# A change to a kernel

A Trainium2 kernel in raw Bass. Each change is traced through the code before it is run; then its result is given, and at the end why.

## The inputs

From the reference program:

~~~python
kernel_name = 'mk_conv_preact_d1_conv_nchw256_r4_c3fd2f'
_drawn_inputs = setup_inputs
def setup_inputs(seed: int=0):
    np.random.seed(seed)
    _w = jnp.asarray
    def _rec_inputs():
        import jax
        import jax.numpy as jnp
        _gk = jax.random.key(seed)
        x = -0.0001732 + 1 * jax.random.normal(jax.random.fold_in(_gk, 1), (8, 64, 48, 48), jnp.float32)
        return x
    x = _rec_inputs()
    def _L0_conv_setup():
        import jax, jax.numpy as jnp
        import numpy as np
        B, IN_C, OUT_C, K, S, H, W = (8, 64, 64, 3, 8, 48, 48)
        key = jax.random.key(seed)
        k1, k2, k3, k4, k5 = jax.random.split(key, 5)
        fan_in = IN_C * K * K
        return {'x': jax.random.normal(k1, (B, IN_C, H, W), jnp.float32), 'coupler_w': jax.random.normal(k2, (S, IN_C, 1, 1), jnp.float32) * 0.05, 'coupler_b': jax.random.normal(k3, (S,), jnp.float32) * 0.05, 'weight': jax.random.normal(k4, (OUT_C, IN_C, S, K, K), jnp.float32) * (1.0 / np.sqrt(fan_in)), 'bias': jax.random.normal(k5, (OUT_C,), jnp.float32) * 0.05}
    _L0_conv_all = _L0_conv_setup()
    _L0_conv_in = {k: v for k, v in _L0_conv_all.items() if k in ('coupler_w', 'coupler_b', 'weight', 'bias')}
    del _L0_conv_all
    return {'x': x, 'L0_conv_coupler_w': _L0_conv_in['coupler_w'], 'L0_conv_coupler_b': _L0_conv_in['coupler_b'], 'L0_conv_weight': _L0_conv_in['weight'], 'L0_conv_bias': _L0_conv_in['bias']}
def setup_inputs(seed=0):
    import zlib
    import numpy as np
    out = dict(_drawn_inputs(seed))
    spreads = {}
    factors = {'L0_conv_coupler_b': 3.982}
    for name, (base, spread) in spreads.items():
        noise = np.random.default_rng([zlib.crc32(name.encode()), seed]).standard_normal(out[name].shape)
        drawn = base * np.exp(spread * noise) if base else spread * noise
        out[name] = jnp.asarray(drawn.astype(out[name].dtype))
    for name, factor in factors.items():
        out[name] = (out[name] * factor).astype(out[name].dtype)
    return out
~~~

## The kernel

This version passes the check below. Parts that the changes do not touch are left out, as marked.

~~~python
from contextlib import ExitStack
from concourse import mybir
F32 = mybir.dt.float32
F16 = mybir.dt.float16
I32 = mybir.dt.int32
ALU = mybir.AluOpType
ACT = mybir.ActivationFunctionType
AX = mybir.AxisListType
P = 128
IMAGES, C, H, W = 8, 64, 48, 48
SETS, K = 8, 3
HW = H * W
ROUNDS = IMAGES // 2
PW = W // 2
PAIRS = H * PW
TPI = PAIRS // P
TILES = 2 * TPI
PADDED = (H + 2) * PW
N = SETS * C
POINTS = (1, 2, 0, 3)
NP = len(POINTS)
CHUNK = 384
CHUNKS = HW // CHUNK
LOADS = 3
EPS = 1e-5
# ... lines 26 to 45 stand in the diff
            return ctx.enter_context(nc.sbuf_tensor(name, shape, dt))
        def sem(name):
            return ctx.enter_context(nc.semaphore(name))
        w_raw = sb("w_raw", [P, K, K, N])
# ... lines 50 to 81 stand in the diff
        norm_scale = sb("norm_scale", [P, 1])
        v_pts = sb("v_pts", [P, NP, PAIRS])
        v_head = sb("v_head", [P, NP, PADDED], F16)
        v_tail = sb("v_tail", [P, NP, PADDED], F16)
        logit = sb("logit", [P, PIX, SETS])
        top = sb("top", [P, PIX])
        total = sb("total", [P, PIX])
        mix = sb("mix", [P, PIX, SETS])
        sel_next = sb("sel_next", [P, PIX * (SETS + 1)])
        sel_now = sb("sel_now", [P, PIX * (SETS + 1)])
        op = [sb(f"op{b}", [P, 2, NP, PADDED], F16) for b in range(2)]
        op_two = [sb(f"op_two{b}", [P, 2, PADDED], F16) for b in range(2)]
        m1_sb = sb("m1_sb", [P, LOOK, N])
        high = sb("high", [P, 2, SETS // 2, C])
        half = sb("half", [P, LOOK, 2, SETS // 2, C])
        quarter = sb("quarter", [P, 2, SETS // 4, C])
        mixed = sb("mixed", [P, 2, C])
        x_res = [sb(f"x_res{b}", [P, TPI, 2, C]) for b in range(2)]
        last_prod = sb("last_prod", [P, 2, SETS, C])
        last_quarter = sb("last_quarter", [P, 2, SETS // 4, C])
        last_mixed = sb("last_mixed", [P, 2, C])
        bias_part = sb("bias_part", [P, BIAS_TILES * 2, C])
        y_out = [sb(f"y_out{b}", [P, TPI, 2, C]) for b in range(2)]
        pair = [ctx.enter_context(nc.psum_tensor(f"pair{s}", [P, 2, N], F32)) for s in range(SETS_OF_BANKS)]
        side = ctx.enter_context(nc.psum_tensor("side", [P, N], F32))
        w_bank = ctx.enter_context(nc.psum_tensor("w_bank", [P, N], F32))
        logit_ps = side[:, 0:PIX * SETS]
# ... lines 109 to 126 stand in the diff
        x_ahead = sem("x_ahead")
# ... lines 128 to 136 stand in the diff
        logit_done = sem("logit_done")
        exp_done = sem("exp_done")
        sel_done = sem("sel_done")
        sel_copied = sem("sel_copied")
        ops_in = [[sem(f"ops_in{b}_{g}") for g in range(2)] for b in range(2)]
# ... lines 142 to 159 left out
        out_v = out.rearrange("(n b) t p k -> n b p t k", b=2)
        sel_now_parts, sel_next_parts = ((sel[:, 0:PIX * SETS].rearrange("p (q s) -> p q s", s=SETS),
                                          sel[:, PIX * SETS:PIX * (SETS + 1)]) for sel in (sel_now, sel_next))
# ... lines 163 to 177 stand in the diff
        block = ctx.enter_context(nc.Block())
        @block.sync
        def _(sp):
# ... lines 181 to 183 left out
            def fill_ops(b, g, m):
                lo, pts = C * b, slice(2 * g, 2 * g + 2)
                heads = v_head[lo:lo + C, pts, :]
                wait(h_done, m * NP + 2 * g + 2)
                sp.dma_start(op[b][0:C, :, pts, :], heads.unsqueeze(1).to_broadcast([C, 2, 2, PADDED])) \
                    .then_inc(ops_in[b][g], 16)
                sp.dma_start(op[b][C:P, 1, pts, 0:PAIRS], heads[:, :, PW:PW + PAIRS]).then_inc(ops_in[b][g], 16)
                if g == 0:
                    sp.dma_start(op_two[b][C:P, :, :], v_head[lo:lo + C, 1, :].unsqueeze(1).to_broadcast([C, 2, PADDED])) \
                        .then_inc(ops_in[b][g], 16)
                else:
                    sp.dma_start(op_two[b][0:C, :, :], heads).then_inc(ops_in[b][g], 16)
                wait(t_done, m * NP + 2 * g + 2)
                sp.dma_start(op[b][C:P, 0, pts, :], v_tail[lo:lo + C, pts, :]).then_inc(ops_in[b][g], 16)
# ... lines 198 to 203 left out
                wait(out_done, n * TILES + b * TPI + t1 + 1)
                sp.dma_start(out_v[n, b, :, t0:t1, :],
                             y_out[b][:, t0:t1, :, :].rearrange("p t a c -> p t (a c)")).then_inc(stored[b], 16)
# ... lines 207 to 216 stand in the diff
            def round_(n, more):
                wait(half_done, n * TILES + SETS_OF_BANKS)
# ... lines 219 to 223 left out
                if more:
# ... lines 225 to 241 left out
        def _(pe):
            def group_sums(m):
                if not isinstance(m, int) or m:
                    pe.wait_ge(prep, m * PREP_CHAIN)
                pe.wait_ge(prep, m * PREP_CHAIN + 2)
                nc.tensor.matmul(group_ps[:, 0:2], mean_mat[:, :], mean_var[:, :], start=True, stop=True)
                nc.tensor.matmul(group_ps[:, 2:3], diff_mat[:, :], mean_var[:, 0:1], start=True, stop=True) \
                    .then_inc(group_done, 1)
            def logits(m):
                pe.wait_ge(t_done, m * NP + 2)
                lg = logit_ps.rearrange("p (b t a s) -> p t a b s", b=2, t=TPI, a=2)
                for t in range(TPI):
# ... lines 254 to 278 stand in the diff
                pe.wait_ge(half_done, n * TILES + i + 1)
                point(b, a, t, pair[i % SETS_OF_BANKS][:, a, :], True, first).then_inc((m1_done, m2_done)[a], 1)
            def first_points(i, n):
                if i % TPI == 0:
                    pe.wait_ge(ops_in[i // TPI][0], (n + 1) * 16 * F_PARTS)
                for a in range(2):
                    first_point(i, a, n)
            def last_points(i, n):
                b, t, s = i // TPI, i % TPI, i % SETS_OF_BANKS
                if t == 0:
                    pe.wait_ge(ops_in[b][1], (n + 1) * 16 * F_PARTS)
# ... lines 290 to 292 left out
            def round_(n, more):
                for i in range(TILES):
# ... lines 295 to 297 left out
                    elif i >= TILES - 2 and more:
                        first_points(i + 2 - TILES, n + 1)
                    if more and i == 3:
                        group_sums(n + 1)
                    if more and i == 11:
                        logits(n + 1)
                if more:
                    first_points(2, n + 1)
# ... lines 306 to 321 stand in the diff
            for a in range(2):
                for i in range(2):
                    first_point(i, a, 0, i == 0)
            first_points(2, 0)
            with pe.Fori(0, ROUNDS - 1) as n:
                round_(n, True)
# ... lines 328 to 355 stand in the diff
                    act.wait_ge(m1_done, n * TILES + i + 1)
# ... lines 357 to 376 stand in the diff
            for b in range(2):
# ... lines 378 to 400 stand in the diff
            round_(ROUNDS - 2, True, False)
            round_(ROUNDS - 1, False, False)
        @block.vector
        def _(dve):
            def statistics(chunks):
                for k in chunks:
                    last = dve.bn_stats(stats[:, k, :], x_raw[:, k * CHUNK:(k + 1) * CHUNK])
                    if k == CHUNKS - 1:
                        last.then_inc(prep, 1)
            def aggregate(m):
                dve.wait_ge(prep, m * PREP_CHAIN + 1)
                dve.nop(nofuse=True)
# ... lines 413 to 436 stand in the diff
                                         cb_all[:, :].unsqueeze(1).to_broadcast([P, PIX, SETS]), ALU.mult, ALU.add) \
                    .then_inc(prep, 1)
            def maximum(m):
                dve.wait_ge(prep, m * PREP_CHAIN + 7)
                dve.tensor_reduce(top[:, :], logit[:, :, :], axis=AX.X, op=ALU.max).then_inc(prep, 1)
            def less_maximum(m):
                dve.wait_ge(prep, m * PREP_CHAIN + 8)
                dve.tensor_tensor(logit[:, :, :], logit[:, :, :], spread(top[:, :], SETS), ALU.subtract).then_inc(prep, 1)
            def add_up(m):
                dve.wait_ge(exp_done, m + 1)
                dve.tensor_reduce(total[:, :], mix[:, :, :], axis=AX.X, op=ALU.add).then_inc(prep, 1)
            def invert(m):
                dve.wait_ge(prep, m * PREP_CHAIN + 10)
                dve.reciprocal(total[:, :], total[:, :]).then_inc(prep, 1)
            def divide(m):
                dve.wait_ge(prep, m * PREP_CHAIN + 11)
                dve.tensor_tensor(logit[:, :, :], mix[:, :, :], spread(total[:, :], SETS), ALU.mult).then_inc(prep, 1)
            def add_up_again(m):
                dve.wait_ge(prep, m * PREP_CHAIN + 12)
                dve.tensor_reduce(top[:, :], logit[:, :, :], axis=AX.X, op=ALU.add).then_inc(prep, 1)
            def invert_again(m):
                dve.wait_ge(prep, m * PREP_CHAIN + 13)
                dve.reciprocal(top[:, :], top[:, :]).then_inc(prep, 1)
            def divide_again(m):
                dve.wait_ge(prep, m * PREP_CHAIN + 14)
                dve.tensor_tensor(mix[:, :, :], logit[:, :, :], spread(top[:, :], SETS), ALU.mult).then_inc(prep, 1)
            def selection(m, dst, signal):
                dve.wait_ge(prep, m * PREP_CHAIN + 15)
                dve.tensor_reduce(dst[1], mix[:, :, :], axis=AX.X, op=ALU.add).then_inc(prep, 1)
                dve.tensor_scalar(dst[0], mix[:, :, :], undo[:, 0:1], None, ALU.mult).then_inc(signal, 1)
            def seed(i, n, pixels=(0, 1)):
                plus, minus = (pair[i % SETS_OF_BANKS][:, a, :] for a in range(2))
                m1 = m1_sb[:, i % LOOK, :]
                if 0 in pixels:
                    dve.wait_ge(m2_done, n * TILES + i + 1)
                    dve.wait_ge(m1_copied, n * TILES + i + 1)
                    dve.tensor_tensor(plus, minus, m1, ALU.add).then_inc(seeded, 1)
                if 1 in pixels:
                    dve.tensor_tensor(minus, m1, minus, ALU.subtract).then_inc(seeded, 1)
# ... lines 476 to 479 left out
            def multiply(i, n):
                dve.wait_ge(half_done, n * TILES + i + SETS_OF_BANKS)
                dve.wait_ge(y_done, n * 2 * TILES + 2 * i + 2)
                dve.tensor_tensor(sets_of(i, 0), sets_of(i, 0), weights_of(i, 0), ALU.mult).then_inc(low_done, 1)
                dve.tensor_tensor(high[:, :, :, :], sets_of(i, SETS // 2), weights_of(i, SETS // 2), ALU.mult) \
                    .then_inc(high_done, 1)
            def halve(i, n):
# ... lines 487 to 489 left out
                dve.tensor_tensor(half[:, i % LOOK, :, :, :].rearrange("p a s c -> p a (s c)"),
                                  pair[i % SETS_OF_BANKS][:, :, 0:N // 2],
                                  high[:, :, :, :].rearrange("p a s c -> p a (s c)"), ALU.add).then_inc(half_done, 1)
            def last_tile(n):
# ... lines 494 to 499 left out
                def product(a):
                    dve.wait_ge(y_done, n * 2 * TILES + 2 * i + a + 1)
                    dve.tensor_tensor(last_prod[:, a, :, :],
                                      pair[i % SETS_OF_BANKS][:, a, :].rearrange("p (s c) -> p s c", c=C),
                                      spread(sel_w[:, 2 * i + a, :], C), ALU.mult).then_inc(last_steps[a], 1)
                def to_four(a):
                    dve.wait_ge(last_steps[a], 1)
                    dve.tensor_tensor(hf[:, a, :, :], last_prod[:, a, 0:SETS // 2, :],
                                      last_prod[:, a, SETS // 2:SETS, :], ALU.add).then_inc(last_steps[a], 1)
# ... lines 509 to 535 left out
            def round_(n, more):
                for i in range(TILES):
                    if i == 0:
                        dve.wait_ge(sel_copied, n + 1)
                    if i + 1 < TILES or more:
# ... lines 541 to 544 left out
                    if more and i == 0:
                        dve.wait_ge(x_ahead, (n + 1) * 16)
                        statistics(range(CHUNKS // 2))
                    if more and i == 1:
                        statistics(range(CHUNKS // 2, CHUNKS))
                    if more and i == 2:
                        aggregate(n + 1)
# ... lines 552 to 558 stand in the diff
                        less_maximum(n + 1)
                    if more and i == 14:
# ... lines 561 to 563 left out
                    if more and i == 15:
# ... lines 565 to 567 left out
                    if more and i == 16:
# ... lines 569 to 571 left out
                    elif more:
                        seed(i + 2 - TILES, n + 1)
                if more:
# ... lines 575 to 660 stand in the diff
            seed(1, 0, (1,))
            invert_again(0)
# ... lines 663 to 667 left out
        @block.gpsimd
        def _(pool):
# ... lines 670 to 693 stand in the diff
                t0, t1 = j * BIAS_TILES, (j + 1) * BIAS_TILES
                q0, q1 = 2 * (b * TPI + t0), 2 * (b * TPI + t1)
                pool.wait_ge(xb_done, done)
                pool.tensor_tensor(bias_part[:, :, :], bias_all[:, :].unsqueeze(1).to_broadcast([P, q1 - q0, C]),
                                   spread(sel_sum[:, q0:q1], C), ALU.mult).then_inc(bias_done, 1)
# ... lines 699 to 701 left out
                pool.tensor_tensor(xr, xr, bias_part[:, :, :], ALU.add).then_inc(xb_done, 1)
            def finish(i, n):
# ... lines 704 to 706 left out
                pool.tensor_tensor(quarter[:, :, :, :].rearrange("p a s c -> p a (s c)"),
                                   hf[:, :, 0:2, :].rearrange("p a s c -> p a (s c)"),
                                   hf[:, :, 2:4, :].rearrange("p a s c -> p a (s c)"), ALU.add).then_inc(half_used, 1)
                pool.wait_ge(half_used, n * TILES + i + 1 + LOOK)
                pool.tensor_tensor(mixed[:, :, :], quarter[:, :, 0, :], quarter[:, :, 1, :], ALU.add).then_inc(mixed_done, 1)
# ... lines 712 to 716 left out
                pool.tensor_tensor(y_out[b][:, t, :, :], mixed[:, :, :], x_res[b][:, t, :, :], ALU.add).then_inc(out_done, 1)
            def round_(n, more):
                input_and_bias(0, 0, n)
                for i in range(TILES):
# ... lines 721 to 726 left out
                    if more and i in POINTS_AT:
                        input_point(n + 1, POINTS_AT.index(i))
                    if more and i in TAILS_TILE:
                        input_tails(n + 1, TAILS_TILE.index(i))
            pool.memset(cw_pair[:, :, :], 0.0).then_inc(cleared, 1)
            pool.memset(minus_half[:, :], -0.5)
            pool.memset(ones[:, :], 1.0)
            for edge in (0, PW + PAIRS):
                pool.memset(v_head[:, :, edge:edge + PW], 0.0)
                last = pool.memset(v_tail[:, :, edge:edge + PW], 0.0)
            last.then_inc(ready, 1)
            pool.wait_ge(ready, 1)
            pool.memset(quarter[:, 0, 0, 0:1], 0.0).then_inc(half_used, LOOK)
# ... lines 740 to 766 stand in the diff
            round_(ROUNDS - 1, False)
def kernel(x, L0_conv_coupler_w, L0_conv_coupler_b, L0_conv_weight, L0_conv_bias):
    import numpy as np
    import concourse.bacc as bacc
    from concourse.bass_utils import run_bass_kernel_spmd
    x = np.asarray(x)
    x_pix = x.transpose(0, 2, 3, 1).reshape(IMAGES, TPI, P, 2 * C)
# ... lines 774 to 780 stand in the diff
        "weight": weight,
        "bias": np.asarray(L0_conv_bias),
        "coupler_w": np.asarray(L0_conv_coupler_w).reshape(SETS, C).T,
        "coupler_b": np.asarray(L0_conv_coupler_b),
        "matrices": matrices,
    }
    host = {name: np.ascontiguousarray(a) for name, a in host.items()}
# ... lines 788 to 793 left out
~~~

## The check

Each version is built for the chip and then run in the instruction-level simulator with its race detector on. The run must end, and the outputs must be finite and agree with the reference within bounds. A version can fail by a data race, a semaphore race, a deadlock, NaN or inf, wrong values, a read of memory that it has not written, or a refusal by the build. The simulator fills memory that was never written with NaN and refuses most reads of bytes that still belong to an earlier tile.

## Change 1, to the kernel above

~~~diff
--- before.py
+++ after.py
@@ -26,20 +26,22 @@
 X_SCALE = 512.0
 W_TOP = 2.0 ** 14
 TINY = 2.0 ** -100
-TAILS_AT = ((1, 3), (5, 5), (8, 10), (11, 13))
+W_TAILS_OF_POINT = ((3, 3), (5, 5), (7, 8), (9, 10))
 PIX = 2 * TILES
 LOOK = 2
 SETS_OF_BANKS = 3
 WARM = 8
-W_STEPS = 11
+W_STEPS = 8
 PREP_CHAIN = 16
 F_PARTS = 4
 BIAS_TILES = 3
 BIAS_PARTS = TPI // BIAS_TILES
 TAIL_PARTS = 2
-HEADS_AT = (9, 10, 13, 14)
-POINTS_AT = (6, 7, 10, 11)
-TAILS_TILE = (8, 9, 12, 13)
+POINTS_AT = (5, 6, 8, 9)
+HEADS_AT = (8, 9, 12, 13)
+TAILS_TILE = (7, 8, 11, 12)
+EDGES_AT = 10
+LOAD_AT = 14
 def program(nc, x, x_pix, weight, bias, coupler_w, coupler_b, matrices, out):
     with ExitStack() as ctx:
         def sb(name, shape, dt=F32):
@@ -50,32 +52,31 @@
         w_sum = sb("w_sum", [P, K, N])
         w_pts = sb("w_pts", [P, 2, K, N])
         w_head = sb("w_head", [P, NP, K, N], F16)
-        w_tail01 = sb("w_tail01", [P, NP, N], F16)
-        w_tail2 = sb("w_tail2", [P, NP, N], F16)
+        w_tail = sb("w_tail", [P, NP, 2, N], F16)
         w_max_part = sb("w_max_part", [P, K])
         w_max = sb("w_max", [P, 2])
-        w_pow2 = sb("w_pow2", [P, 2])
-        w_top = sb("w_top", [1, 2])
+        tiny = sb("tiny", [P, 2])
         magnitude = sb("magnitude", [P, 2])
         inverse = sb("inverse", [P, 2])
         scale = sb("scale", [P, 2])
         half_scale = sb("half_scale", [P, 2])
         minus_half_scale = sb("minus_half_scale", [P, 2])
         undo = sb("undo", [P, 2])
-        ones = sb("ones", [1, P])
+        ones = sb("ones", [P, P])
         ones_exp = sb("ones_exp", [1, 1])
         cw_pair = sb("cw_pair", [P, 2, SETS])
-        cw_pts = sb("cw_pts", [P, 2, 2, 2, 2 * SETS], F16)
+        cw_pts = sb("cw_pts", [P, 2, 3, 2 * SETS], F16)
         cb_all = sb("cb_all", [P, SETS])
         bias_all = sb("bias_all", [P, C])
-        mats = sb("mats", [P, 3, P])
-        mean_mat, diff_mat, ident = (mats[:, k, :] for k in range(3))
+        mats = sb("mats", [P, 2, P])
+        mean_mat, diff_mat = (mats[:, k, :] for k in range(2))
         minus_half = sb("minus_half", [P, 1])
         x_raw = sb("x_raw", [P, HW])
-        x_norm = sb("x_norm", [P, HW])
         stats = sb("stats", [P, CHUNKS, 6])
         mean_var = sb("mean_var", [P, 2])
-        group = sb("group", [P, 3])
+        mean = sb("mean", [P, 1])
+        twice_mean = sb("twice_mean", [P, 1])
+        shift = sb("shift", [P, 1])
         diff_sq = sb("diff_sq", [P, 1])
         var_eps = sb("var_eps", [P, 1])
         rstd = sb("rstd", [P, 1])
@@ -109,18 +110,19 @@
         group_ps = side[:, PIX * SETS:PIX * SETS + 3]
         mats_loaded = sem("mats_loaded")
         small_loaded = sem("small_loaded")
-        w_loaded = [sem(f"w_loaded{r}") for r in range(K)]
+        w_low = [sem(f"w_low{r}") for r in range(K)]
+        w_high = [sem(f"w_high{r}") for r in range(K)]
         ready = sem("ready")
         cleared = sem("cleared")
         w_bounds = sem("w_bounds")
         w_chain = sem("w_chain")
-        w_col = sem("w_col")
-        w_cast = sem("w_cast")
+        w_added = sem("w_added")
         w_sums = sem("w_sums")
         w_point1 = sem("w_point1")
         w_point2 = sem("w_point2")
-        w_heads = sem("w_heads")
+        w_heads = [sem(f"w_heads{k}") for k in range(NP)]
         w_tails = sem("w_tails")
+        w_minus = sem("w_minus")
         c_heads = sem("c_heads")
         c_tails = sem("c_tails")
         x_loaded = [sem(f"x_loaded{k}") for k in range(LOADS)]
@@ -128,9 +130,11 @@
         prep = sem("prep")
         group_done = sem("group_done")
         rstd_done = sem("rstd_done")
-        norm_done = sem("norm_done")
+        twice_done = sem("twice_done")
+        scale_ready = sem("scale_ready")
         v_done = sem("v_done")
-        late_points = sem("late_points")
+        v_first = [sem(f"v_first{k}") for k in range(NP)]
+        v_scaled = sem("v_scaled")
         edge_done = sem("edge_done")
         h_done = sem("h_done")
         t_done = sem("t_done")
@@ -163,15 +167,13 @@
         sel_w, sel_sum = sel_now_parts
         def spread(ap, n):
             return ap.unsqueeze(2).to_broadcast([P, ap.shape[1], n])
-        def v_count(m, k):
-            return k if isinstance(m, int) and m == 0 else m * NP - 2 + k
-        def point_operands(k):
-            even, odd = (x_norm[:, :].rearrange("p (q a) -> p q a", a=2)[:, :, a] for a in range(2))
-            e_rows, o_rows, v_rows = (v.rearrange("p (h w) -> p h w", w=PW) for v in (even, odd, v_pts[:, k, :]))
-            return ((v_pts[:, 0, :], even, odd),
-                    (v_pts[:, 1, :], odd, even),
-                    (v_rows[:, :, 1:PW], o_rows[:, :, 0:PW - 1], o_rows[:, :, 1:PW]),
-                    (v_rows[:, :, 0:PW - 1], e_rows[:, :, 1:PW], e_rows[:, :, 0:PW - 1]))[k]
+        def point_operands(k, rows=slice(0, H)):
+            even, odd = (x_raw[:, :].rearrange("p (h w a) -> p h w a", w=PW, a=2)[:, rows, :, a] for a in range(2))
+            v_rows = v_pts[:, k, :].rearrange("p (h w) -> p h w", w=PW)[:, rows, :]
+            return ((v_rows, even, odd),
+                    (v_rows, odd, even),
+                    (v_rows[:, :, 1:PW], odd[:, :, 0:PW - 1], odd[:, :, 1:PW]),
+                    (v_rows[:, :, 0:PW - 1], even[:, :, 1:PW], even[:, :, 0:PW - 1]))[k]
         def x_part(m, k):
             cols = slice(k * (HW // LOADS), (k + 1) * (HW // LOADS))
             return x_raw[:, cols], x_pair[m, :, cols]
@@ -207,10 +209,10 @@
             for k in range(LOADS):
                 sp.dma_start(*x_part(0, k)).then_inc(x_loaded[k], 16)
             sp.dma_start(mats[:, :, :], matrices).then_inc(mats_loaded, 16)
-            for r in range(K):
-                for half_p in range(2):
+            for half_p, loaded in ((0, w_low), (1, w_high)):
+                for r in range(K):
                     sp.dma_start(w_raw[C * half_p:C * half_p + C, r, :, :].rearrange("p b n -> p (b n)"),
-                                 weight[:, r, :]).then_inc(w_loaded[r], 16)
+                                 weight[:, r, :]).then_inc(loaded[r], 16)
             fill_ops(0, 0, 0)
             fill_ops(0, 1, 0)
             load_res(0, 0)
@@ -254,25 +256,27 @@
                     at = slice(PW + t * P, PW + (t + 1) * P)
                     parts = [(v, k, c) for k in range(2) for v, c in ((v_head, 0), (v_head, 1), (v_tail, 0))]
                     for n, (v, k, c) in enumerate(parts):
-                        last = nc.tensor.matmul(lg[:, t, :, :, :], v[:, k, at], cw_pts[:, k, c, :, :],
+                        last = nc.tensor.matmul(lg[:, t, :, :, :], v[:, k, at], cw_pts[:, c, 1 - k:3 - k, :],
                                                 start=n == 0, stop=n == len(parts) - 1)
                 last.then_inc(logit_done, 1)
             def point(b, j, t, dst, fresh, first=False):
                 at = t * P
-                if first:
-                    pe.wait_ge(w_heads, j + 1)
                 for r in range(K):
+                    if first and (j == 0 or r == 0):
+                        pe.wait_ge(w_heads[j], r + 1)
                     nc.tensor.matmul(dst, op[b][:, 0, j, at + r * PW:at + r * PW + P], w_head[:, j, r, :],
                                      start=fresh and r == 0, stop=False, skip_group_check=True)
                 if first:
-                    pe.wait_ge(w_tails, TAILS_AT[j][0])
+                    pe.wait_ge(w_tails, W_TAILS_OF_POINT[j][0])
+                    if j == 3:
+                        pe.wait_ge(w_minus, 1)
                 after = slice(at + 2 * PW, at + 2 * PW + P)
                 if j != 1:
-                    nc.tensor.matmul(dst, op[b][:, 0, j, after] if j == 0 else op_two[b][:, j - 2, after], w_tail2[:, j, :],
+                    nc.tensor.matmul(dst, op[b][:, 0, j, after] if j == 0 else op_two[b][:, j - 2, after], w_tail[:, j, 1, :],
                                      start=False, stop=False, skip_group_check=True)
                 if first:
-                    pe.wait_ge(w_tails, TAILS_AT[j][1])
-                return nc.tensor.matmul(dst, op[b][:, 1, j, at:at + P], w_tail01[:, j, :],
+                    pe.wait_ge(w_tails, W_TAILS_OF_POINT[j][1])
+                return nc.tensor.matmul(dst, op[b][:, 1, j, at:at + P], w_tail[:, j, 0, :],
                                         start=False, stop=True, skip_group_check=True)
             def first_point(i, a, n, first=False):
                 b, t = i // TPI, i % TPI
@@ -306,16 +310,13 @@
             pe.wait_ge(mats_loaded, 16)
             group_sums(0)
             pe.wait_ge(ready, 1)
-            pe.wait_ge(w_chain, 4)
-            for k in range(2):
-                last = nc.tensor.matmul(w_bank[0:1, k * P:(k + 1) * P], w_pow2[:, k:k + 1], ident[:, :], start=True, stop=True)
-            last.then_inc(w_col, 1)
-            pe.wait_ge(w_chain, 5)
-            nc.tensor.matmul(w_bank[:, 2 * P:2 * P + 2], ones[0:1, :], w_top[0:1, :], start=True, stop=True).then_inc(w_cast, 1)
+            pe.wait_ge(w_chain, 2)
+            nc.tensor.matmul(w_bank[:, 0:2], ones[:, :], tiny[:, :], start=True, stop=False)
+            nc.tensor.matmul(w_bank[:, 0:2], ones[:, :], w_max[:, :], start=False, stop=True).then_inc(w_added, 1)
             pe.wait_ge(h_done, 1)
-            pe.wait_ge(w_chain, 6)
+            pe.wait_ge(w_chain, 3)
             for k in range(WARM):
-                nc.tensor.matmul(w_bank[:, :], v_head[:, 0, 0:P], v_head[:, 0, 0:N], start=True, stop=True)
+                nc.tensor.matmul(w_bank[:, :], v_head[:, 1, 0:P], v_head[:, 1, 0:N], start=True, stop=True)
             pe.wait_ge(c_tails, 1)
             logits(0)
             pe.wait_ge(ops_in[0][0], 16 * F_PARTS)
@@ -328,28 +329,47 @@
             round_(ROUNDS - 1, False)
         @block.scalar
         def _(act):
-            def input_heads(m, k, first=False):
-                if first and k >= 2:
-                    act.wait_ge(late_points, k - 1)
-                else:
-                    act.wait_ge(v_done, v_count(m, k + 1))
+            def edge(m, k):
+                v_rows = v_pts[:, k, :].rearrange("p (h w) -> p h w", w=PW)
+                x_rows = x_raw[:, :].rearrange("p (h w a) -> p h w a", w=PW, a=2)
+                col, a = ((0, 1), (PW - 1, 0))[k - 2]
+                act.activation(v_rows[:, :, col:col + 1], x_rows[:, :, col:col + 1, a], ACT.Identity,
+                               bias=mean[:, 0:1], scale=-1.0).then_inc(edge_done, 1)
+            def edges(m):
+                act.wait_ge(scale_ready, m + 1)
+                act.wait_ge(t_done, m * NP)
+                for k in range(2, NP):
+                    edge(m, k)
+            def scaled_point(m, k):
+                act.wait_ge(scale_ready, m + 1)
+                act.wait_ge(v_done, (m - 1) * NP + k + 1)
                 if k >= 2:
-                    v_rows = v_pts[:, k, :].rearrange("p (h w) -> p h w", w=PW)
-                    x_rows = x_norm[:, :].rearrange("p (h w a) -> p h w a", w=PW, a=2)
-                    col, a = ((0, 1), (PW - 1, 0))[k - 2]
-                    act.activation(v_rows[:, :, col:col + 1], x_rows[:, :, col:col + 1, a], ACT.Copy, scale=-1.0) \
-                        .then_inc(edge_done, 1)
                     act.wait_ge(edge_done, m * 2 + k - 1)
-                if not first:
-                    for b in range(2):
-                        act.wait_ge(ops_in[b][k // 2], m * 16 * F_PARTS)
-                    act.wait_ge(logit_done, m)
+                act.activation(v_pts[:, k, :], v_pts[:, k, :], ACT.Identity, bias=shift[:, 0:1] if k == 0 else 0.0,
+                               scale=norm_scale[:, 0:1]).then_inc(v_scaled, 1)
+            def input_heads(m, k):
+                act.wait_ge(v_scaled, (m - 1) * NP + k + 1)
+                for b in range(2):
+                    act.wait_ge(ops_in[b][k // 2], m * 16 * F_PARTS)
+                act.wait_ge(logit_done, m)
                 act.activation(v_head[:, k, PW:PW + PAIRS], v_pts[:, k, :], ACT.Copy).then_inc(h_done, 1)
+            def first_heads(k):
+                act.wait_ge(scale_ready, 1)
+                act.wait_ge(v_first[k], LOADS if k == 1 else 1)
+                if k >= 2:
+                    edge(0, k)
+                    act.wait_ge(edge_done, k - 1)
+                act.activation(v_head[:, k, PW:PW + PAIRS], v_pts[:, k, :], ACT.Copy, scale=norm_scale[:, 0:1]).then_inc(h_done, 1)
             def exponentials(m):
                 act.wait_ge(prep, m * PREP_CHAIN + 9)
                 act.activation(mix[:, :, :], logit[:, :, :], ACT.Exp).then_inc(exp_done, 1)
             def load_ahead(m):
-                act.wait_ge(norm_done, m)
+                act.wait_ge(edge_done, m * 2)
+                if isinstance(m, int) and m == 1:
+                    for k in range(NP):
+                        act.wait_ge(v_first[k], LOADS if k == 1 else 1)
+                else:
+                    act.wait_ge(v_done, (m - 1) * NP)
                 act.dma_start(x_raw[:, :], x_pair[m, :, :]).then_inc(x_ahead, 16)
             def round_(n, more, ahead):
                 for i in range(TILES):
@@ -357,20 +377,29 @@
                     act.wait_ge(seeded, n * 2 * TILES + 2 * i + 2)
                     act.activation(m1_sb[:, i % LOOK, :], pair[i % SETS_OF_BANKS][:, 0, :], ACT.Copy) \
                         .then_inc(m1_copied, 1)
+                    if more and i == EDGES_AT:
+                        edges(n + 1)
                     if more and i in HEADS_AT:
+                        scaled_point(n + 1, HEADS_AT.index(i))
                         input_heads(n + 1, HEADS_AT.index(i))
-                    if ahead and i == 11:
+                    if ahead and i == LOAD_AT:
                         load_ahead(n + 2)
                     if more and i == 15:
                         exponentials(n + 1)
-            def w_heads_of(k):
+            def w_heads_of(k, rows=slice(0, K)):
                 if k == 0:
-                    act.wait_ge(w_point1, K)
+                    act.wait_ge(w_point1, rows.stop)
                 if k == 1:
                     act.wait_ge(w_point2, 1)
-                src = w_pts[:, k, :, :] if k < 2 else w_raw[:, :, 2 * (k - 2), :]
-                act.activation(w_head[:, k, :, :], src, ACT.Copy,
-                               scale=half_scale[:, 0:1] if k < 2 else scale[:, 0:1]).then_inc(w_heads, 1)
+                src = w_pts[:, k, rows, :] if k < 2 else w_raw[:, rows, 2 * (k - 2), :]
+                act.activation(w_head[:, k, rows, :], src, ACT.Copy,
+                               scale=half_scale[:, 0:1] if k < 2 else scale[:, 0:1]).then_inc(w_heads[k], 1)
+            def bound_of(r):
+                act.wait_ge(w_low[r], 16)
+                if r:
+                    act.wait_ge(w_bounds, r)
+                act.activation(w_pts[0:C, 1, :, :], w_raw[0:C, r, :, :], ACT.Abs, accum_out=w_max_part[0:C, r:r + 1]) \
+                    .then_inc(w_bounds, 1)
             act.dma_start(bias_all[:, :], bias.partition_broadcast(P)).then_inc(small_loaded, 16)
             act.dma_start(cb_all[:, :], coupler_b.partition_broadcast(P)).then_inc(small_loaded, 16)
             act.wait_ge(cleared, 1)
@@ -378,23 +407,23 @@
                 act.dma_start(cw_pair[C * b:C * b + C, b, :], coupler_w).then_inc(small_loaded, 16)
             act.wait_ge(ready, 1)
             act.activation(ones_exp[:, :], ones[0:1, 0:1], ACT.Exp)
-            for r in range(K):
-                if r == K - 1:
-                    input_heads(0, 0, True)
-                act.wait_ge(w_loaded[r], 16 * 2)
-                if r:
-                    act.wait_ge(w_bounds, r)
-                act.activation(w_pts[:, 1, :, :], w_raw[:, r, :, :], ACT.Abs, accum_out=w_max_part[:, r:r + 1]) \
-                    .then_inc(w_bounds, 1)
-            input_heads(0, 1, True)
+            bound_of(0)
+            bound_of(1)
+            first_heads(1)
+            bound_of(2)
+            first_heads(0)
+            act.wait_ge(w_chain, W_STEPS)
+            w_heads_of(0, slice(0, 1))
+            first_heads(2)
+            w_heads_of(0, slice(1, 2))
+            first_heads(3)
+            w_heads_of(0, slice(2, 3))
+            w_heads_of(1)
+            w_heads_of(2)
+            act.wait_ge(w_tails, 6)
+            act.activation(w_tail[C:P, 3, 1, :], w_tail[C:P, 2, 1, :], ACT.Copy, scale=-1.0).then_inc(w_minus, 1)
+            w_heads_of(3)
             load_ahead(1)
-            act.wait_ge(w_chain, W_STEPS)
-            w_heads_of(0)
-            w_heads_of(1)
-            input_heads(0, 2, True)
-            input_heads(0, 3, True)
-            w_heads_of(2)
-            w_heads_of(3)
             exponentials(0)
             with act.Fori(0, ROUNDS - 2) as n:
                 round_(n, True, True)
@@ -413,24 +442,18 @@
                 dve.bn_aggr(mean_var[:, :], stats[:, :, :]).then_inc(prep, 1)
             def group_variance(m):
                 dve.wait_ge(group_done, m + 1)
-                dve.tensor_copy(group[:, :], group_ps).then_inc(prep, 1)
-                dve.wait_ge(prep, m * PREP_CHAIN + 3)
-                dve.tensor_tensor(diff_sq[:, :], group[:, 2:3], group[:, 2:3], ALU.mult).then_inc(prep, 1)
+                dve.wait_ge(edge_done, m * 2)
+                dve.tensor_copy(mean[:, :], group_ps[:, 0:1]).then_inc(prep, 1)
+                dve.tensor_tensor(diff_sq[:, :], group_ps[:, 2:3], group_ps[:, 2:3], ALU.mult).then_inc(prep, 1)
                 dve.wait_ge(prep, m * PREP_CHAIN + 4)
-                dve.scalar_tensor_tensor(var_eps[:, :], group[:, 1:2], EPS, diff_sq[:, :], ALU.add, ALU.add).then_inc(prep, 1)
-            def normalise(m, first=False):
+                dve.scalar_tensor_tensor(var_eps[:, :], group_ps[:, 1:2], EPS, diff_sq[:, :], ALU.add, ALU.add).then_inc(prep, 1)
+            def scale_and_shift(m):
                 dve.wait_ge(rstd_done, m + 1)
+                dve.wait_ge(h_done, m * NP)
                 dve.tensor_scalar(norm_scale[:, :], rstd[:, :], X_SCALE, None, ALU.mult).then_inc(prep, 1)
                 dve.wait_ge(prep, m * PREP_CHAIN + 6)
-                if not first:
-                    dve.wait_ge(v_done, v_count(m, 0))
-                    dve.wait_ge(edge_done, m * 2)
-                dve.tensor_scalar(x_norm[:, :], x_raw[:, :], group[:, 0:1], norm_scale[:, 0:1],
-                                  ALU.subtract, ALU.mult).then_inc(norm_done, 1)
-            def input_point(k):
-                dve.wait_ge(norm_done, 1)
-                v_out, left, right = point_operands(k)
-                dve.tensor_tensor(v_out, left, right, ALU.add if k == 0 else ALU.subtract).then_inc(v_done, 1)
+                dve.scalar_tensor_tensor(shift[:, :], mean[:, :], -2.0, norm_scale[:, :], ALU.mult, ALU.mult) \
+                    .then_inc(scale_ready, 1)
             def with_bias(m):
                 dve.wait_ge(logit_done, m + 1)
                 dve.scalar_tensor_tensor(logit[:, :, :], logit_ps.rearrange("p (q s) -> p q s", s=SETS), undo[:, 1:2],
@@ -552,7 +575,7 @@
                     if more and i == 4:
                         group_variance(n + 1)
                     if more and i == 5:
-                        normalise(n + 1)
+                        scale_and_shift(n + 1)
                     if more and i == 12:
                         with_bias(n + 1)
                         maximum(n + 1)
@@ -575,86 +598,112 @@
                     take_selection(n + 1)
             dve.memset(diff_sq[:, :], 0.0).then_inc(seeded, 2 * LOOK)
             dve.memset(var_eps[:, :], 0.0).then_inc(half_done, SETS_OF_BANKS)
-            def w_tails_of(k, parts=(0, 1, 2)):
-                src = w_pts[:, k, :, :] if k < 2 else w_raw[:, :, 2 * (k - 2), :]
-                for part in parts:
-                    if part == 0:
-                        dve.wait_ge(w_heads, k + 1)
-                    lo, hi, r, tail = ((0, P if k == 0 else C, 2, w_tail2), (0, C, 0, w_tail01), (C, P, 1, w_tail01))[part]
-                    by = half_scale[lo:hi, 0:1] if k < 2 else scale[lo:hi, 0:1]
-                    dve.scalar_tensor_tensor(tail[lo:hi, k, :], src[lo:hi, r, :], by, w_head[lo:hi, k, r, :],
-                                             ALU.mult, ALU.subtract).then_inc(w_tails, 1)
+            def first_point_tails():
+                for r, lo, hi, slot in ((0, 0, C, 0), (1, C, P, 0), (2, 0, P, 1)):
+                    dve.wait_ge(w_heads[0], r + 1)
+                    dve.scalar_tensor_tensor(w_tail[lo:hi, 0, slot, :], w_pts[lo:hi, 0, r, :], half_scale[lo:hi, 0:1],
+                                             w_head[lo:hi, 0, r, :], ALU.mult, ALU.subtract).then_inc(w_tails, 1)
             def second_point_tails():
-                dve.wait_ge(w_heads, 2)
-                for r, lo, hi in ((0, 0, C), (1, C, P)):
-                    dve.scalar_tensor_tensor(w_tail01[lo:hi, 1, :], w_pts[lo:hi, 1, r, :], half_scale[lo:hi, 0:1],
+                dve.wait_ge(w_heads[1], 1)
+                for r, lo, hi, k, slot in ((0, 0, C, 1, 0), (1, C, P, 1, 0), (2, C, P, 2, 1)):
+                    dve.scalar_tensor_tensor(w_tail[lo:hi, k, slot, :], w_pts[lo:hi, 1, r, :], half_scale[lo:hi, 0:1],
                                              w_head[lo:hi, 1, r, :], ALU.mult, ALU.subtract).then_inc(w_tails, 1)
-                for k, by, op1 in ((2, half_scale, ALU.subtract), (3, minus_half_scale, ALU.add)):
-                    dve.scalar_tensor_tensor(w_tail2[C:P, k, :], w_pts[C:P, 1, 2, :], by[C:P, 0:1], w_head[C:P, 1, 2, :],
-                                             ALU.mult, op1).then_inc(w_tails, 1)
+            def last_point_tails(k, part):
+                dve.wait_ge(w_heads[k], 1)
+                src = w_raw[:, :, 2 * (k - 2), :]
+                if part == 0:
+                    dve.scalar_tensor_tensor(w_tail[0:C, k, :, :], src[0:C, 0:K:2, :], scale[0:C, 0:1],
+                                             w_head[0:C, k, 0:K:2, :], ALU.mult, ALU.subtract).then_inc(w_tails, 1)
+                else:
+                    dve.scalar_tensor_tensor(w_tail[C:P, k, 0, :], src[C:P, 1, :], scale[C:P, 0:1],
+                                             w_head[C:P, k, 1, :], ALU.mult, ALU.subtract).then_inc(w_tails, 1)
             def coupler_parts():
                 cw = cw_pair[:, :, :].rearrange("p b s -> p (b s)")
-                parts = ((0, 0, half_scale), (0, 1, half_scale), (1, 0, minus_half_scale), (1, 1, half_scale))
+                cw_two = cw.unsqueeze(1).to_broadcast([P, 2, 2 * SETS])
                 dve.wait_ge(w_chain, W_STEPS)
-                for k, a, by in parts:
-                    last = dve.tensor_scalar(cw_pts[:, k, 0, a, :], cw, by[:, 1:2], None, ALU.mult)
-                last.then_inc(c_heads, 1)
+                dve.tensor_scalar(cw_pts[:, 0, 1:3, :], cw_two, half_scale[:, 1:2], None, ALU.mult)
+                dve.tensor_scalar(cw_pts[:, 0, 0, :], cw, minus_half_scale[:, 1:2], None, ALU.mult).then_inc(c_heads, 1)
                 dve.wait_ge(c_heads, 1)
-                for k, a, by in parts:
-                    last = dve.scalar_tensor_tensor(cw_pts[:, k, 1, a, :], cw, by[:, 1:2], cw_pts[:, k, 0, a, :],
-                                                    ALU.mult, ALU.subtract)
-                last.then_inc(c_tails, 1)
-            def input_tails_of(k):
-                dve.wait_ge(h_done, k + 1)
-                dve.tensor_tensor(v_tail[:, k, PW:PW + PAIRS], v_pts[:, k, :], v_head[:, k, PW:PW + PAIRS],
-                                  ALU.subtract).then_inc(t_done, 1)
+                dve.scalar_tensor_tensor(cw_pts[:, 1, 1:3, :], cw_two, half_scale[:, 1:2], cw_pts[:, 0, 1:3, :],
+                                         ALU.mult, ALU.subtract)
+                dve.scalar_tensor_tensor(cw_pts[:, 1, 0, :], cw, minus_half_scale[:, 1:2], cw_pts[:, 0, 0, :],
+                                         ALU.mult, ALU.subtract).then_inc(c_tails, 1)
+            def first_input_point():
+                v_out, even, odd = point_operands(0)
+                dve.wait_ge(twice_done, 1)
+                dve.scalar_tensor_tensor(v_out, even, twice_mean[:, 0:1], odd, ALU.subtract, ALU.add).then_inc(v_first[0], 1)
+            def fourth_input_point():
+                v_out, left, right = point_operands(3)
+                dve.tensor_tensor(v_out, left, right, ALU.subtract).then_inc(v_first[3], 1)
+            def input_tails_of(k, nth):
+                dve.wait_ge(h_done, nth)
+                dve.scalar_tensor_tensor(v_tail[:, k, PW:PW + PAIRS], v_pts[:, k, :], norm_scale[:, 0:1],
+                                         v_head[:, k, PW:PW + PAIRS], ALU.mult, ALU.subtract).then_inc(t_done, 1)
+            def kernel_sum(r):
+                dve.wait_ge(w_high[r], 16)
+                dve.wait_ge(w_low[r], 16)
+                dve.tensor_tensor(w_sum[:, r, :], w_raw[:, r, 0, :], w_raw[:, r, 2, :], ALU.add).then_inc(w_sums, 1)
+            def kernel_point1(r):
+                dve.wait_ge(w_sums, r + 1)
+                dve.tensor_tensor(w_pts[:, 0, r, :], w_sum[:, r, :], w_raw[:, r, 1, :], ALU.add).then_inc(w_point1, 1)
+            def kernel_point2():
+                dve.wait_ge(w_sums, K)
+                dve.wait_ge(w_bounds, K)
+                dve.tensor_tensor(w_pts[:, 1, :, :], w_sum[:, :, :], w_raw[:, :, 1, :], ALU.subtract).then_inc(w_point2, 1)
+            def weight_bound():
+                dve.wait_ge(w_bounds, K)
+                dve.tensor_reduce(w_max[0:C, 0:1], w_max_part[0:C, :], axis=AX.X, op=ALU.max).then_inc(w_chain, 1)
+            def scales():
+                dve.wait_ge(w_added, 1)
+                dve.tensor_scalar(magnitude[:, :].bitcast(I32), w_bank[:, 0:2].bitcast(I32), 0x7F800000, None,
+                                  ALU.bitwise_and).then_inc(w_chain, 1)
+                dve.wait_ge(w_chain, 3)
+                dve.reciprocal(inverse[:, :], magnitude[:, :]).then_inc(w_chain, 1)
+                dve.tensor_scalar(undo[:, :], magnitude[:, :], 1.0 / (W_TOP * X_SCALE), None, ALU.mult).then_inc(w_chain, 1)
+                dve.wait_ge(w_chain, 4)
+                for dst, by in ((half_scale, W_TOP / 2), (minus_half_scale, -W_TOP / 2), (scale, W_TOP)):
+                    dve.tensor_scalar(dst[:, :], inverse[:, :], by, None, ALU.mult).then_inc(w_chain, 1)
+            dve.memset(tiny[:, :], TINY)
+            dve.memset(w_max[C:P, 0:1], 0.0).then_inc(cleared, 1)
             for j in range(LOADS):
                 dve.wait_ge(x_loaded[j], 16)
                 statistics(range(j * CHUNKS // LOADS, (j + 1) * CHUNKS // LOADS))
             aggregate(0)
-            group_variance(0)
             dve.wait_ge(small_loaded, 16 * 4)
+            dve.wait_ge(cleared, 2)
             dve.tensor_reduce(w_max[:, 1:2], cw_pair[:, :, :].rearrange("p b s -> p (b s)"), axis=AX.X, op=ALU.max,
                               apply_absolute_value=True).then_inc(w_chain, 1)
-            normalise(0, True)
-            for k in range(2):
-                input_point(k)
-            dve.wait_ge(ready, 1)
-            input_tails_of(0)
-            dve.wait_ge(w_bounds, K)
-            dve.tensor_reduce(w_max[:, 0:1], w_max_part[:, :], axis=AX.X, op=ALU.max).then_inc(w_chain, 1)
-            dve.wait_ge(w_chain, 2)
-            dve.tensor_scalar(w_max[:, :], w_max[:, :], TINY, None, ALU.max).then_inc(w_chain, 1)
-            dve.wait_ge(w_chain, 3)
-            dve.tensor_scalar(w_pow2[:, :].bitcast(I32), w_max[:, :].bitcast(I32), 0x7F800000, None,
-                              ALU.bitwise_and).then_inc(w_chain, 1)
-            dve.wait_ge(w_sums, K)
-            dve.tensor_tensor(w_pts[:, 1, :, :], w_sum[:, :, :], w_raw[:, :, 1, :], ALU.subtract).then_inc(w_point2, 1)
-            dve.wait_ge(w_col, 1)
-            dve.tensor_reduce(w_top[0:1, :], w_bank[0:1, 0:2 * P].rearrange("p (k q) -> p k q", k=2), axis=AX.X,
-                              op=ALU.max).then_inc(w_chain, 1)
-            input_tails_of(1)
-            dve.wait_ge(w_cast, 1)
-            dve.tensor_copy(magnitude[:, :], w_bank[:, 2 * P:2 * P + 2]).then_inc(w_chain, 1)
-            dve.wait_ge(w_chain, 6)
-            dve.reciprocal(inverse[:, :], magnitude[:, :]).then_inc(w_chain, 1)
-            dve.tensor_scalar(undo[:, :], magnitude[:, :], 1.0 / (W_TOP * X_SCALE), None, ALU.mult).then_inc(w_chain, 1)
-            dve.wait_ge(w_chain, 7)
-            for dst, by in ((half_scale, W_TOP / 2), (minus_half_scale, -W_TOP / 2), (scale, W_TOP)):
-                dve.tensor_scalar(dst[:, :], inverse[:, :], by, None, ALU.mult).then_inc(w_chain, 1)
+            group_variance(0)
+            dve.tensor_scalar(twice_mean[:, :], group_ps[:, 0:1], 2.0, None, ALU.mult).then_inc(twice_done, 1)
+            scale_and_shift(0)
+            first_input_point()
+            fourth_input_point()
+            input_tails_of(1, 1)
+            weight_bound()
+            kernel_sum(0)
+            kernel_point1(0)
+            scales()
+            input_tails_of(0, 2)
             coupler_parts()
-            w_tails_of(0)
+            kernel_sum(1)
+            kernel_point1(1)
+            input_tails_of(2, 3)
+            kernel_sum(2)
+            kernel_point1(2)
+            kernel_point2()
+            first_point_tails()
+            input_tails_of(3, 4)
             second_point_tails()
             with_bias(0)
             maximum(0)
             less_maximum(0)
-            w_tails_of(2)
-            w_tails_of(3, (0,))
+            last_point_tails(2, 0)
+            last_point_tails(2, 1)
             seed(0, 0)
             add_up(0)
-            w_tails_of(3, (1,))
+            last_point_tails(3, 0)
             invert(0)
-            w_tails_of(3, (2,))
+            last_point_tails(3, 1)
             divide(0)
             seed(1, 0, (0,))
             add_up_again(0)
@@ -670,24 +719,25 @@
             def inverse_deviation(m):
                 pool.wait_ge(prep, m * PREP_CHAIN + 5)
                 pool.tensor_tensor(rstd[:, :], var_eps[:, :], minus_half[:, :], ALU.pow).then_inc(rstd_done, 1)
-            def input_tails(m, k, first=False):
+            def input_tails(m, k):
                 pool.wait_ge(h_done, m * NP + k + 1)
-                if first:
-                    pool.wait_ge(t_done, k)
-                for b in range(0 if first else 2):
+                for b in range(2):
                     pool.wait_ge(ops_in[b][k // 2], m * 16 * F_PARTS)
-                if not first:
-                    pool.wait_ge(logit_done, m)
+                pool.wait_ge(logit_done, m)
                 for part in range(TAIL_PARTS):
                     lo, hi = part * (PAIRS // TAIL_PARTS), (part + 1) * (PAIRS // TAIL_PARTS)
                     last = pool.tensor_tensor(v_tail[:, k, PW + lo:PW + hi], v_pts[:, k, lo:hi],
                                               v_head[:, k, PW + lo:PW + hi], ALU.subtract)
                 last.then_inc(t_done, 1)
             def input_point(m, k):
-                pool.wait_ge(norm_done, m + 1)
-                pool.wait_ge(t_done, m * NP - NP + k + 1)
+                pool.wait_ge(x_ahead, m * 16)
+                pool.wait_ge(t_done, m * NP - NP + 2 * (k // 2) + 2)
                 v_out, left, right = point_operands(k)
                 pool.tensor_tensor(v_out, left, right, ALU.add if k == 0 else ALU.subtract).then_inc(v_done, 1)
+            def raw_point(k, j):
+                rows = slice(j * (H // LOADS), (j + 1) * (H // LOADS))
+                v_out, left, right = point_operands(k, rows)
+                pool.tensor_tensor(v_out, left, right, ALU.subtract).then_inc(v_first[k], 1)
             def input_and_bias(b, j, n):
                 pool.wait_ge(sel_copied, n + 1)
                 done = (n * 2 + b) * BIAS_PARTS + j
@@ -740,27 +790,12 @@
             pool.memset(mixed[:, 0, 0:1], 0.0).then_inc(out_done, 1)
             for b in range(2):
                 pool.memset(y_out[b][:, 0, 0, 0:1], 0.0).then_inc(stored[b], 16)
-            def kernel_sum(r):
-                pool.wait_ge(w_loaded[r], 16 * 2)
-                pool.tensor_tensor(w_sum[:, r, :], w_raw[:, r, 0, :], w_raw[:, r, 2, :], ALU.add).then_inc(w_sums, 1)
-            def kernel_point1(r):
-                pool.wait_ge(w_sums, r + 1)
-                pool.tensor_tensor(w_pts[:, 0, r, :], w_sum[:, r, :], w_raw[:, r, 1, :], ALU.add).then_inc(w_point1, 1)
+            for j in range(LOADS):
+                pool.wait_ge(x_loaded[j], 16)
+                raw_point(1, j)
             inverse_deviation(0)
-            kernel_sum(0)
-            kernel_sum(1)
-            kernel_point1(0)
-            kernel_sum(2)
-            kernel_point1(1)
-            kernel_point1(2)
-            def late_point(k):
-                pool.wait_ge(norm_done, 1)
-                v_out, left, right = point_operands(k)
-                pool.tensor_tensor(v_out, left, right, ALU.subtract).then_inc(late_points, 1)
-            for k in range(2, NP):
-                late_point(k)
-            for k in range(2, NP):
-                input_tails(0, k, True)
+            v_out, left, right = point_operands(2)
+            pool.tensor_tensor(v_out, left, right, ALU.subtract).then_inc(v_first[2], 1)
             pool.wait_ge(small_loaded, 16 * 4)
             with pool.Fori(0, ROUNDS - 1) as n:
                 round_(n, True)
@@ -774,7 +809,7 @@
     weight = np.asarray(L0_conv_weight).transpose(1, 3, 4, 2, 0).reshape(C, K, K * N)
     same_group = np.kron(np.eye(P // 2, dtype=np.float32), np.ones((2, 2), np.float32))
     eye = np.eye(P, dtype=np.float32)
-    matrices = np.stack([0.5 * same_group, eye - 0.5 * same_group, eye], axis=1)
+    matrices = np.stack([0.5 * same_group, eye - 0.5 * same_group], axis=1)
     host = {
         "x": x,
         "x_pix": x_pix,
~~~

### Trace

1. The hunks in diff order.
- Constants: `W_TAILS_OF_POINT`, `W_STEPS` 11 to 8, and the tile slots for points, edges, heads, tails and load.
- Buffers: `w_tail` merges two buffers. `tiny`, `mean`, `twice_mean` and `shift` are new. `ones` becomes [P,P] and `cw_pts` has three column blocks. `x_norm`, `group` and `ident` go.
- Semaphores: `w_low`/`w_high`, `w_added`, `w_heads[k]`, `w_minus`, `twice_done`, `scale_ready`, `v_first[k]` and `v_scaled`.
- `point_operands` now reads `x_raw`. Weight loads are split by half.
- PE: coupler indices, waits in `point`, and a ones-matmul into `w_bank[:, 0:2]`.
- ACT: edges, scaled points, first heads, weight heads by row, `bound_of` on partitions 0:C, and `w_minus`.
- DVE: group statistics read `group_ps` directly, a new prologue, and `dve.memset(w_max[C:P, 0:1], 0.0).then_inc(cleared, 1)`.
- Pool: raw points for point 1, and point 2 in the prologue. The host stacks two matrices.

2. Weight chain. `w_chain` takes 1 from the coupler maximum, 2 from `weight_bound`, 3 from the mask, 4 and 5 from `inverse` and `undo`, and 6 to 8 from three scales. That equals `W_STEPS = 8`. The wait for 4 before the scales covers the reciprocal. PE waits for 2 before reading `w_max` and `tiny`. The `tiny` memset precedes on the DVE queue with a chain of waited work after it. `ones` is covered by `ready`. Closed.

3. Magnitude. The sum over 128 partitions replaces a maximum. A partition's sum of |w| over 1536 values is near 51, and over 64 partitions it is near 3300, so the power of two is about 2048 and the scale is 8. Weights near 0.33 in fp16 with a tail stay accurate to about 1e-7. Coupler sum is near 10, half scale 1024, values near 50. No overflow. Closed.

4. Weight tails. `first_point_tails` gives 1 to 3, `second_point_tails` 4 to 6, then `last_point_tails` 7 to 10. `((3, 3), (5, 5), (7, 8), (9, 10))` matches: point 1 needs slots r=0 and r=1 (4 and 5). Point 2 needs `w_tail[C:P, 2, 1]` (6) and its 0:C half (7), then 8. Point 3 adds `w_minus`, which ACT issues after `w_tails` 6. Closed.

5. Coupler indices. For k=0, `cw_pts[:, c, 1:3, :]` is (half, half). For k=1 it is 0:2, (minus half, half). These are the old `parts` values. Closed.

6. Can the prologue deadlock? ACT does bounds 0 and 1, `first_heads(1)` (needs `scale_ready` and `v_first[1]` = 3 from Pool), bound 2, then `first_heads(0)`, then waits for `w_chain` 8. DVE reaches it through `weight_bound` (needs bound 2), `kernel_sum(0)` and `scales`. DVE's `input_tails_of(2, 3)` needs `first_heads(2)`, which follows `w_heads_of(0, slice(0, 1))`, needing only `w_point1` 1. Row 1 needs `kernel_point1(1)`, issued earlier than that tails call. `w_minus` waits for 6, which needs `w_heads[1]`, already issued by ACT. No cycle.

7. Input counts. `h_done` comes in point order 1, 0, 2, 3. `input_tails_of(1,1)`, `(0,2)`, `(2,3)`, `(3,4)` agree, and `fill_ops` waits at 2 and 4. PE at `h_done` 1 warms with `v_head[:, 1]`. `prep` reaches 6 with `norm_scale` as before, so `with_bias` still makes 7. Closed.

8. Steady rounds, m = 1. At tile 5 DVE scales, with `h_done` 4 met. Pool makes points at tiles 5, 6, 8, 9 after `x_ahead` and `t_done`. ACT edges at 10 wait for `t_done` 4. `scaled_point` for k=2 at tile 12 waits for `edge_done` 3. `load_ahead(2)` at 14 waits for `edge_done` 4 and `v_done` 4, and the statistics reads precede `scale_ready`, which the edges waited on. For m = 1 the first load waits for every `v_first`. `mean` is rewritten only after `edge_done` 2m. Closed.

9. `dve.tensor_tensor(diff_sq[:, :], group_ps[:, 2:3], group_ps[:, 2:3], ALU.mult)` has two tensor inputs in PSUM. The Trainium skill's page "PSUM — Partial Sum Buffer" says a VectorE instruction may take at most one and that the chip reads the second as zeros with no error. On the chip `diff_sq` would be 0. Channel means over 2304 samples are near 0.02, so the lost term is about 2e-4 of a variance near 1, or 1e-4 in the scale. Whether build or simulator acts on it is not shown. This is a real fault, with an uncertain symptom.

10. `cleared`. Before the change its printed increment was one: `pool.memset(cw_pair[:, :, :], 0.0).then_inc(cleared, 1)`. ACT does `act.wait_ge(cleared, 1)` and then issues the DMAs `cw_pair[C * b:C * b + C, b, :]` from `coupler_w`. Now DVE also increments `cleared` by 1. DVE's own wait was set to 2, but ACT's stayed at 1.

11. Does anything order the two increments? DVE reaches its memset after memsets of `diff_sq`, `var_eps` and `tiny`, none of which waits for Pool. Pool's memset is the first printed instruction of its prologue and waits for nothing from DVE. So the value 1 may come from DVE alone. ACT then starts the coupler DMAs while Pool's zeroing of the same `cw_pair` bytes may be pending, and zeros can overwrite the coupler weights. No other wait stands between: `ready` is waited for after the DMAs. If Pool increments first the data is right, but the wait is ambiguous on every schedule.

12. Ranking. The `cleared` ambiguity is met at the start of the run, and its wait for 1 can be satisfied by either of two unordered increments. The `cw_pair` write overlap is its consequence. The two-PSUM-input square comes later if the build accepts it, and would be a refusal if the build checks it. The forecast is a semaphore race on `cleared`.

Verdict before the run: it fails with a semaphore race (chance of passing: 6 in 100).

### Result

The version was refused by the build.

~~~text
AssertionError: tensor_tensor: in0 and in1 cannot both be in PSUM; an instruction reads at most one non-scalar input from PSUM (copy one to SBUF first)
  line 826, in kernel: program(nc, out=out, **args)
  line 432, in program: @block.vector
  line 676, in _: group_variance(0)
  line 447, in group_variance: dve.tensor_tensor(diff_sq[:, :], group_ps[:, 2:3], group_ps[:, 2:3], ALU.mult).then_inc(prep, 1)
~~~

## Trying a fix

Step 9 found it: line 447, called by `group_variance(0)` at line 676, gives `tensor_tensor` the column `group_ps[:, 2:3]` as both in0 and in1, both in PSUM. Steps 10 and 11 name a second fault, the two unordered increments of `cleared`, also mended here.

~~~diff
--- before.py
+++ after.py
@@ -403,5 +403,5 @@
             act.dma_start(bias_all[:, :], bias.partition_broadcast(P)).then_inc(small_loaded, 16)
             act.dma_start(cb_all[:, :], coupler_b.partition_broadcast(P)).then_inc(small_loaded, 16)
-            act.wait_ge(cleared, 1)
+            act.wait_ge(cleared, 2)
             for b in range(2):
                 act.dma_start(cw_pair[C * b:C * b + C, b, :], coupler_w).then_inc(small_loaded, 16)
@@ -444,6 +444,8 @@
                 dve.wait_ge(group_done, m + 1)
                 dve.wait_ge(edge_done, m * 2)
-                dve.tensor_copy(mean[:, :], group_ps[:, 0:1]).then_inc(prep, 1)
-                dve.tensor_tensor(diff_sq[:, :], group_ps[:, 2:3], group_ps[:, 2:3], ALU.mult).then_inc(prep, 1)
+                dve.tensor_copy(mean[:, :], group_ps[:, 0:1])
+                dve.tensor_copy(diff_sq[:, :], group_ps[:, 2:3]).then_inc(prep, 1)
+                dve.wait_ge(prep, m * PREP_CHAIN + 3)
+                dve.tensor_tensor(diff_sq[:, :], diff_sq[:, :], diff_sq[:, :], ALU.mult).then_inc(prep, 1)
                 dve.wait_ge(prep, m * PREP_CHAIN + 4)
                 dve.scalar_tensor_tensor(var_eps[:, :], group_ps[:, 1:2], EPS, diff_sq[:, :], ALU.add, ALU.add).then_inc(prep, 1)
~~~

The square now reads only SBUF, after a wait for its copy. `prep` still gains 3 and 4 there, so `PREP_CHAIN` holds, and the unsignalled `mean` copy precedes the third increment on one queue. ACT's wait for 2 counts both increments of `cleared`, and neither memset waits for ACT. No buffer is added. The remaining risk is a fault in the long new prologue or in the left-out lines, which the refusal kept from running. Chance of passing: 77 in 100.

The patched version passed the check.

The pass confirms both hunks together: the build accepts the square, and the checker finds no race with ACT waiting for 2 on `cleared`. Neither hunk was tested alone, so the run does not prove that the old wait for 1 would have failed, and the patched version was not run on a chip. The patch cures the refusal. It gives up only the direct PSUM read in the square, for one copy and one wait.

## Why change 1 failed

The deciding rule is that a VectorE instruction may take at most one tensor input from PSUM. The Trainium skill's page "PSUM — Partial Sum Buffer" gives it, and the builder asserts it while tracing, before anything executes. Before the change, `dve.tensor_copy(group[:, :], group_ps)` put both inputs of the square in SBUF, and a wait for `prep` at `m * PREP_CHAIN + 3` ordered the square after that copy.

On a chip. The build refuses this version, so no program exists and nothing reaches a chip.

The trace in hindsight. Step 9 quoted the right line and the right rule, then left open whether the build enforces it, and step 12 ranked the fault below `cleared`. This operand rule can be judged from the printed call and from the printed lines that place `group_ps` in the PSUM tensor `side`, and a build refusal comes before every race in the run. The ranking went by the order in which the run would meet the faults.

Steps 10 and 11 hold on the printed lines: Pool and DVE both increment `cleared`, while ACT waited for 1, and neither increment is ordered after the other or after that wait. That race was never run by itself. The patched version counts both increments before the coupler DMAs.

Step 2 closed the `tiny` memset on its place in the DVE queue. The patched version keeps that memset without an increment of its own and passes, so the check accepts the later DVE increments as covering it.

To carry over. When a change drops a PSUM-to-SBUF copy and lets VectorE read PSUM directly, count the PSUM tensor inputs of each rewritten instruction, a tensor used twice counting twice. Rank such an operand fault, which the builder can refuse, ahead of any race in the run.
